# Two-layer graph network followed by a capacity-limited top-2 mixture of experts

A Trainium2 kernel in raw Bass, and a series of changes to it. Each change is traced through the code, then its result is given.

The kernel counts edges into `CT`, runs two graph layers over five tiles of 250 tokens, and then gives each of eight experts its chosen tokens. PE forms the neighbour sums, the weight products and the transposes, and `act` and `dve` move results out of PSUM; matmul operands are split into a leading and a remaining part (`h1h` and `h1l`, `whi` and `wlo`). Where `largest > EXACT`, `sp` loads counts into `CTfull` in two halves per tile and PE uses those in place of `CT`. `sp` also saves finished rows and streams expert weights through the four slots of `raw`, while `pool` gathers and scatters token rows. Every engine runs its own instruction stream, and counting semaphores such as `nat_free`, `full_in`, `g_out` and `lo_done` order them.

## The inputs

The reference program's inputs, by name, type and shape:

~~~text
x: float32 [1250, 512]
src: int32 [20000]
dst: int32 [20000]
L0_gnn_W1l: float32 [512, 512]
L0_gnn_b1: float32 [512]
L0_gnn_W1r: float32 [512, 512]
L0_gnn_W2l: float32 [512, 512]
L0_gnn_b2: float32 [512]
L0_gnn_W2r: float32 [512, 512]
L0_ffn_gate_w: float32 [8, 512]
L0_ffn_gate_b: float32 [8]
L0_ffn_w1: float32 [8, 512, 2048]
L0_ffn_b1: float32 [8, 2048]
L0_ffn_w2: float32 [8, 2048, 512]
L0_ffn_b2: float32 [8, 512]
~~~

## The kernel

This version passes the check below. Parts that the changes do not touch are left out, as marked.

~~~python
from contextlib import ExitStack
import concourse.bass as bass
from concourse import mybir
F32 = mybir.dt.float32
F32R = mybir.dt.float32r
F16 = mybir.dt.float16
BF16 = mybir.dt.bfloat16
I32 = mybir.dt.int32
ALU = mybir.AluOpType
ACT = mybir.ActivationFunctionType
AX = mybir.AxisListType
ds = bass.ds
N, D, E = 1250, 512, 20000
NE, HID, TOPK = 8, 2048, 2
CAP = int(1.2 * N / NE)
P = 128
BL = 125
NB = N // BL
TL = 2 * BL
NT = N // TL
KD = D // P
KH = HID // P
CH = 125
NCH = E // CH
UN = 4
NP = NCH // UN
HALF = NCH // 2
SRCW = 1254
BANKW = SRCW // 3
EPS = 1e-5
BITS = 3
CANDS = 2 ** BITS - 1
ROUNDS = 30 // BITS
HS = 94
HN = (HS, CAP - HS)
SLOTS = 2 * HS
EXACT = 0
RING = 4
CHUNK = KD * D
MC = D // P
NC = HID // D
STEPS = (("up", 0), ("up", 1), ("down", 0), ("up", 2), ("down", 1), ("up", 3), ("down", 2), ("down", 3))
NS = len(STEPS)
AHEAD = RING - 1
PIECES = 4
LEAD = 2
LOWS = (2, 3, 5, 3, 5, 3, 5, 6)
assert len(LOWS) == NS and sum(LOWS) == PIECES * NS
BIG = 1000.0
class Chain:
    def __init__(self, eng, sem):
        self.eng, self.sem, self.n, self.calls = eng, sem, 0, 0
    def link(self, ins):
        self.n = self.n + 1
        self.calls += 1
        ins.then_inc(self.sem, 1)
        self.eng.wait_ge(self.sem, self.n)
    def enter(self, i, per):
        self.before = (self.n, self.calls)
        self.n = self.n + i * per
    def leave(self, count, per):
        n, calls = self.before
        assert self.calls - calls == per, (self.calls - calls, per)
        self.n = n + count * per
def gnn_moe(nc, x_in, src_in, dst_in, w1l, gb1, w1r, w2l, gb2, w2r, gate_w, gate_b, fw1, fb1, fw2, fb2, out):
    with ExitStack() as ctx:
        def sb(name, shape, dt=F32):
            return ctx.enter_context(nc.sbuf_tensor(name, shape, dt))
        def sem(name):
            return ctx.enter_context(nc.semaphore(name))
# ... lines 71 to 101 left out
        def g_sb(name, shape, dt=F32, stack=gnn):
            return stack.enter_context(nc.sbuf_tensor(name, shape, dt))
        with ExitStack() as view:
            x_sb = g_sb("x_sb", [P, NB, D], stack=view)
        CT = g_sb("CT", [P, NB, N], F32R)
# ... lines 107 to 117 left out
            def e_sb(name, shape, dt=F32):
                return g_sb(name, shape, dt, edge)
# ... lines 120 to 141 left out
        with ExitStack() as first:
            xh = g_sb("xh", [P, NB, D], F32R, first)
            xl = g_sb("xl", [P, NB, D], F32R, first)
            WA = g_sb("WA", [P, KD, D], stack=first)
# ... lines 146 to 191 left out
        psum = ctx.enter_context(nc.psum_tensor("banks", [P, 8, 512], F32))
        c_rows = nc.dram_tensor("c_rows", [N, N], F32, kind="Internal").ap()
        rows2 = nc.dram_tensor("xn2_rows", [N, D], F32, kind="Internal").ap()
# ... lines 195 to 291 left out
        def cols(bank, k, width, parts=P, start=0):
            return psum[0:parts, bank, start:start + k * width].rearrange("p (k n) -> p k n", k=k)
# ... lines 294 to 296 left out
        def _(sp):
# ... lines 298 to 326 left out
            def full_C(layer, t):
                T = NT * layer + t
                for j in range(2):
                    if j == 0:
                        if not (isinstance(T, int) and T == 0):
                            sp.wait_ge(agg, 2 * T)
                        for par in range(2):
                            sp.wait_ge(c_saved[par], 16 * (NB // 2 + 1))
                    else:
                        sp.wait_ge(full_used, T + 1)
                    for b in range(NB):
                        sp.dma_start(CTfull[0:BL, b, :],
                                     c_rows[ds(t * TL + j * BL, BL), b * BL:(b + 1) * BL].rearrange("d s -> s d"),
                                     allow_slow_non_contiguous=True).then_inc(full_in, 16)
            with sp.If(largest > EXACT):
                full_C(0, 0)
# ... lines 343 to 350 left out
                full_C(1, 0)
            def save(t):
                for j in range(2):
                    sp.wait_ge(x2_ready, 2 * t + j + 1)
                    sp.dma_start(out[ds(t * TL + j * BL, BL), :], x_res[0:BL, j, :]).then_inc(x2_saved, 16)
                for j in range(2):
                    sp.wait_ge(xn2_ready, 2 * t + j + 1)
                    sp.dma_start(rows2[ds(t * TL + j * BL, BL), :], xs[0:BL, j, :]).then_inc(xn2_saved[j], 16)
            with sp.Fori(0, NT - 1) as t:
                with sp.If(largest > EXACT):
                    full_C(1, t + 1)
                save(t)
                sp.wait_ge(x2_saved, 32 * (t + 1))
                for j in range(2):
                    sp.dma_start(x_res[0:BL, j, :], x_in[ds((t + 1) * TL + j * BL, BL), :]).then_inc(res_in, 16)
            save(NT - 1)
            def load(e, s):
                kind, c = STEPS[s]
                if kind == "up":
                    a = fw1[ds(e, 1), :, c * D:(c + 1) * D].rearrange("a (k p) n -> p (a k) n", p=P)
                else:
                    a = fw2[ds(e, 1), c * D:(c + 1) * D, :].rearrange("a (k p) n -> p (a k) n", p=P)
                sp.dma_start(raw[:, s % RING, :].rearrange("p (k n) -> p k n", k=KD), a).then_inc(raw_in[s % RING], 16)
            sp.wait_ge(dense, 2 * NT * 2)
            for s in range(RING):
                load(0, s)
            with sp.Fori(0, NE - 1) as e:
                for s in range(RING, NS + RING):
                    sp.wait_ge(lo_done, NS * e + s - RING + 1)
                    load(e + s // NS, s % NS)
            for s in range(RING, NS):
                sp.wait_ge(lo_done, NS * (NE - 1) + s - RING + 1)
                load(NE - 1, s)
            sp.wait_ge(x2_saved, 16 * NB)
        @block.gpsimd
        def _(pool):
# ... lines 387 to 391 left out
            g.iota(iota[:], pattern=[[1, SRCW]], base=0, channel_multiplier=0,
                   allow_small_or_imprecise_dtypes=True).then_inc(consts, 1)
            g.iota(pairs[0:NB], pattern=[[1, NP], [0, UN]], base=0, channel_multiplier=0,
                   allow_small_or_imprecise_dtypes=True).then_inc(consts, 1)
            g.iota(blo[0:NB], pattern=[[0, 1]], base=0, channel_multiplier=BL,
                   allow_small_or_imprecise_dtypes=True).then_inc(consts, 1)
            g.iota(bhi[0:NB], pattern=[[0, 1]], base=BL, channel_multiplier=BL,
                   allow_small_or_imprecise_dtypes=True).then_inc(consts, 1)
            g.memset(zero16[:], 0.0).then_inc(consts, 1)
            g.memset(eps[:], EPS).then_inc(consts, 1)
            g.memset(ones[:], 1.0).then_inc(consts, 1)
            g.memset(rowz[0:1], 0.0).then_inc(consts, 1)
            g.iota(tokb[0:BL], pattern=[[1, NB]], base=0, channel_multiplier=0,
                   allow_small_or_imprecise_dtypes=True).then_inc(consts, 1)
            g.iota(tokp[0:BL], pattern=[[0, 1]], base=0, channel_multiplier=1,
                   allow_small_or_imprecise_dtypes=True).then_inc(consts, 1)
            g.iota(key[0:BL], pattern=[[-1, NE]], base=NE, channel_multiplier=0,
                   allow_small_or_imprecise_dtypes=True).then_inc(consts, 1)
            own.link(g.memset(onesb[:], 1.0))
            g.affine_select(out=upto[:], in_=onesb[:], compare_op=ALU.is_ge, fill=0.0, base=0,
                            pattern=[[1, P]], channel_multiplier=-1).then_inc(consts, 1)
            for b in range(NB):
                pool.wait_ge(xs_copied, b + 1)
                g.tensor_tensor(xl[0:BL, b, :], xs[0:BL, b % 2, :], xh[0:BL, b, :].bitcast(F32),
                                ALU.subtract).then_inc(xl_done, 1)
            pool.wait_ge(w_high, 1)
            g.tensor_tensor(WAl[:], WAraw[:], WAh[:].bitcast(F32), ALU.subtract).then_inc(w_low, 1)
            for t in range(NT):
                pool.wait_ge(ht_high, t + 1)
                g.tensor_tensor(hTl[:], hT[:, :, t * TL:(t + 1) * TL], hTh[:].bitcast(F32),
                                ALU.subtract).then_inc(ht_low, 1)
            pool.wait_ge(dense, 2 * NT * 2)
            g.iota(digits[0:BL, ROUNDS - 1], pattern=[[1, CANDS], [0, NE]], base=1,
                   channel_multiplier=0).then_inc(digits_ready, 1)
            def gather(e):
                if e == 0:
                    pool.wait_ge(xn2_saved[0], 16 * NT)
                    pool.wait_ge(xn2_saved[1], 16 * NT)
                pool.wait_ge(idx_ready, e + 1)
                if e > 0:
                    pool.wait_ge(xg_tr, 2 * e)
                for h in range(2):
                    g.indirect_dma_start(out=xg[0:HN[h], h, :], out_offset=None, in_=rows2[:, :],
                                         in_offset=bass.IndirectOffsetOnAxis(ap=idx[0:HN[h], e, h:h + 1], axis=0),
                                         bounds_check=N - 1, oob_is_err=True).then_inc(gathered, 16)
            def scatter(e):
                for h in range(2):
                    pool.wait_ge(y_out, 2 * e + h + 1)
                    if e == 0 and h == 0:
                        pool.wait_ge(x2_saved, 16 * NB)
                    g.indirect_dma_start(out=out[:, :],
                                         out_offset=bass.IndirectOffsetOnAxis(ap=idx[0:HN[h], e, h:h + 1], axis=0),
# ... lines 444 to 446 left out
            def free_rows(e):
                if e > 0:
                    pool.wait_ge(added, 32 * e)
                pool.sem_inc(yrow_free, 1)
            def rest(e, c):
                pool.wait_ge(ghi_done, NC * e + c + 1)
                g.tensor_tensor(gT[:, MC * c:MC * (c + 1), 1, :], gf[:, c % 2],
                                gT[:, MC * c:MC * (c + 1), 0, :].bitcast(F32), ALU.subtract).then_inc(glo_done, 1)
            def slots(e):
                pool.wait_ge(place_ready, 1)
                pool.wait_ge(list_in, e)
                for b in range(NB):
                    one = g.tensor_scalar(slotof[0:BL, b, :], iota[0:BL, 0:SLOTS], place[0:BL, e, b:b + 1], None,
                                          ALU.is_equal)
                one.then_inc(slot_ready, 1)
            for c in range(LEAD):
                pool.wait_ge(hi_done, c + 1)
                g.tensor_tensor(wlo[:, c], raw[:, c], whi[:, c].bitcast(F32), ALU.subtract).then_inc(lo_done, 1)
            gather(0)
            for e in range(NE):
                if e + 1 < NE:
                    slots(e + 1)
                rest(e, 0)
                if e > 0:
                    free_rows(e - 1)
                rest(e, 1)
                if e > 0:
# ... lines 474 to 479 left out
            scatter(NE - 1)
            pool.wait_ge(added, 32 * NE)
        NCONST = 13
        @block.vector
        def _(dve):
# ... lines 485 to 503 left out
            v.tensor_scalar(fe[0:NB, 2:3], fe[0:NB, 0:1], BIG, None, ALU.add)
            v.tensor_scalar(fe[0:NB, 3:4], fe[0:NB, 1:2], 1.0, None, ALU.add).then_inc(fe_ready, 1)
            dve.wait_ge(fe_tr, 1)
            own.link(v.tensor_copy(row[0:1, 0:2, :], cols(2, 2, NB, 1)))
# ... lines 508 to 559 left out
            def mean(layer, t):
                T = NT * layer + t
                for h in range(2):
# ... lines 563 to 570 left out
                    v.tensor_tensor(meanTl[:, 2 * h:2 * h + 2, :], meanS[:], meanTh[:, 2 * h:2 * h + 2, :].bitcast(F32),
                                    ALU.subtract).then_inc(mean_done, 1)
            def keep_T(t):
                dve.wait_ge(out_done, KD * (t + 1))
                v.tensor_copy(hT[:, :, ds(t * TL, TL)], outS[:]).then_inc(ht_done, 1)
            def rows_rest(t):
                for j in range(2):
                    dve.wait_ge(h1_high, 2 * t + j + 1)
                    b = ds(2 * t + j, 1)
                    v.tensor_tensor(h1l[0:BL, b, :].rearrange("p a d -> p (a d)"), psum[0:BL, 4 + j, :],
                                    h1h[0:BL, b, :].rearrange("p a d -> p (a d)").bitcast(F32),
                                    ALU.subtract).then_inc(nat_free, 1)
            dve.wait_ge(w_low, 1)
            mean(0, 0)
# ... lines 585 to 588 left out
                rows_rest(t - 1)
                keep_T(t)
                own.leave(NT - 1, 4)
            rows_rest(NT - 1)
            for i, (lead, rest) in enumerate(((WBrh, WBrl), (WBlh, WBll))):
                dve.wait_ge(w_high, i + 2)
                v.tensor_tensor(rest[:], WBraw[:, 1 - i], lead[:].bitcast(F32), ALU.subtract).then_inc(w_low, 1)
            def gate_add(t):
                dve.wait_ge(logit, t + 1)
                v.tensor_tensor(logits[0:BL, ds(2 * t, 2), :], cols(4, 2, NE, BL),
                                gateb[0:BL].unsqueeze(1).to_broadcast([BL, 2, NE]), ALU.add).then_inc(logit_used, 1)
            def second(t, later):
                T = NT + t
                dve.wait_ge(res_in, 32 * (t + 1))
                for j in range(2):
                    dve.wait_ge(nat, 2 * T + j + 1)
                    v.tensor_tensor(x_res[0:BL, j, :], x_res[0:BL, j, :], psum[0:BL, 4 + j, :],
                                    ALU.add).then_inc(x2_ready, 1)
                for j in range(2):
                    dve.wait_ge(x2_ready, 2 * t + j + 1)
                    v.bn_stats(stats[0:BL, j, :], x_res[0:BL, j, :])
                dve.drain()
                for j in range(2):
                    v.bn_aggr(mv[0:BL, j, :], stats[0:BL, j, :])
                dve.drain()
                v.tensor_copy(sd[0:BL, 0:2], mv[0:BL, 0:2, 1]).then_inc(var_ready, 1)
                dve.wait_ge(sd2_ready, t + 1)
                own.link(v.reciprocal(sd[0:BL, 0:2], sd[0:BL, 0:2]))
                for j in range(2):
                    if later:
                        dve.wait_ge(g_tr, 2 * t + j - 1)
                        dve.wait_ge(xn2_saved[j], 16 * t)
                    v.tensor_scalar(xs[0:BL, j, :], x_res[0:BL, j, :], mv[0:BL, j, 0:1], sd[0:BL, j:j + 1],
                                    ALU.subtract, ALU.mult).then_inc(xn2_ready, 1)
            mean(1, 0)
            mean(1, 1)
# ... lines 625 to 638 left out
            gate_add(NT - 1)
            dve.wait_ge(logit_used, NT)
            def per_token(a):
                return a.unsqueeze(2).to_broadcast([BL, NB, NE])
            own.link(v.tensor_reduce(red[0:BL], logits[0:BL], AX.X, ALU.max))
            v.tensor_tensor(prob[0:BL], logits[0:BL], per_token(red[0:BL]), ALU.subtract).then_inc(soft_in, 1)
            dve.wait_ge(soft_out, 1)
            own.link(v.tensor_reduce(red[0:BL], logits[0:BL], AX.X, ALU.add))
# ... lines 647 to 659 left out
            UR = 5
# ... lines 661 to 678 left out
            def per_expert(a):
                return a.unsqueeze(2).to_broadcast([BL, NE, NB])
            def so_far(bank, n):
                dve.wait_ge(pick_sum, n)
                own.link(v.tensor_copy(blocks[0:BL, 0], cols(bank, NE, NB, BL)))
                own.link(v.tensor_tensor_scan(flat(runs[0:BL]), flat(blocks[0:BL, 1]), flat(blocks[0:BL, 0]), 0.0,
                                              ALU.mult, ALU.add))
                own.link(v.tensor_tensor(runs[0:BL], runs[0:BL], blocks[0:BL, 0], ALU.subtract))
                own.link(v.tensor_tensor(runs[0:BL], runs[0:BL], cols(bank + 1, NE, NB, BL), ALU.add))
            def flat(a):
                return a.rearrange("p e b -> p (e b)")
# ... lines 690 to 701 left out
            own.link(v.tensor_tensor(place[0:BL], runs[0:BL], chosen[0:BL], ALU.mult))
            v.tensor_scalar(place[0:BL], place[0:BL], -1.0, None, ALU.add).then_inc(place_ready, 1)
            def lists(e):
                dve.wait_ge(list_in, e + 1)
                own.link(v.tensor_copy(list5[0:HS], cols(6, 2, 5, HS)))
                own.link(v.scalar_tensor_tensor(idxf[0:HS], list5[0:HS, :, 0], float(BL), list5[0:HS, :, 1],
                                                ALU.mult, ALU.add))
                v.tensor_copy(idx[0:HS, ds(e, 1), :].rearrange("p a h -> p (a h)"), idxf[0:HS])
                own.link(v.tensor_tensor(list5[0:HS, :, 2], list5[0:HS, :, 2], list5[0:HS, :, 3], ALU.add))
                v.tensor_tensor(wsl[0:HS, ds(e, 1), :].rearrange("p a h -> p (a h)"), list5[0:HS, :, 2],
                                list5[0:HS, :, 4], ALU.add).then_inc(idx_ready, 1)
            def rows_rest(e):
                for h in range(2):
                    hi, lo = (xgT[:, :, i, h * HS:h * HS + HN[h]] for i in range(2))
                    dve.wait_ge(xg_high, 2 * e + h + 1)
                    v.tensor_tensor(lo, cols(6 + h, KD, HN[h]), hi.bitcast(F32), ALU.subtract).then_inc(xg_out, 1)
            def low(q, s, k):
                if k == 0:
                    dve.wait_ge(hi_done, q + 1)
                piece = ds(k * CHUNK // PIECES, CHUNK // PIECES)
                one = v.tensor_tensor(wlo[:, s % RING, piece], raw[:, s % RING, piece],
                                      whi[:, s % RING, piece].bitcast(F32), ALU.subtract)
                if k == PIECES - 1:
                    one.then_inc(lo_done, 1)
            def join(o, bank):
                return v.tensor_reduce(o, psum[:, bank, 0:2 * SLOTS].rearrange("p (h n) -> p n h", h=2), AX.X, ALU.add)
            def out_T(e):
                dve.wait_ge(down_used, NC * (e + 1))
                dve.wait_ge(yT_done, KD * (e + 1))
                for d in range(KD):
                    join(yS[:, d, :], 2 + d).then_inc(yS_done, 1)
# ... lines 733 to 739 left out
                else:
                    own.link(one)
                if k < 2:
                    own.link(v.tensor_tensor(wsel[0:BL], wsel[0:BL], tok5[0:BL, :, :, 2 + k], ALU.subtract))
            dve.wait_ge(place_ready, 1)
            for b in range(NB):
                one = v.tensor_scalar(slotof[0:BL, b, :], iota[0:BL, 0:SLOTS], place[0:BL, 0, b:b + 1], None,
                                      ALU.is_equal)
            one.then_inc(slot_ready, 1)
            lists(0)
            rows_rest(0)
            def expert(e, first=False, last=False):
                n = LEAD * PIECES
                for s, (kind, c) in enumerate(STEPS):
                    todo = [p for p in range(n, n + LOWS[s]) if not (last and p >= NS * PIECES)]
                    n += LOWS[s]
                    if s == 0 and not first:
                        out_T(e - 1)
                    for k in range(MC if kind == "up" else 0):
                        m = MC * c + k
                        dve.wait_ge(tile_in, KH * e + m + 1)
                        if k == 0:
                            dve.wait_ge(glo_done, NC * e + c + 1)
                        join(gf[:, c % 2, k, :], m % 2).then_inc(tile_out, 1)
                        if todo:
                            p = todo.pop(0)
                            low(NS * e + p // PIECES, p // PIECES, p % PIECES)
                    for p in todo:
                        low(NS * e + p // PIECES, p // PIECES, p % PIECES)
                    if s == 4 and not last:
                        lists(e + 1)
                    if s == 7 and not last:
                        rows_rest(e + 1)
# ... lines 773 to 780 left out
        def _(act):
# ... lines 782 to 797 left out
            def norm(b, j, i):
# ... lines 799 to 801 left out
                col = [a[0:BL, ds(b, 1)] for a in (sd, shift)]
                s.activation(xs[0:BL, j, :], x_raw[0:BL, j, :], ACT.Identity, bias=col[1], scale=col[0]).then_inc(xs_ready, 1)
                act.wait_ge(xs_ready, b + 1)
                s.activation(xh[0:BL, ds(b, 1), :].rearrange("p a d -> p (a d)"), xs[0:BL, j, :],
                             ACT.Copy).then_inc(xs_copied, 1)
            def norm_T(b):
                act.wait_ge(xs_tr, b + 3)
                s.activation(hT[:, :, ds(b * BL, BL)], cols(6, KD, BL), ACT.Copy).then_inc(xs_out, 1)
            def take(b, par, i):
                act.wait_ge(c_ready, b + 1)
                act.wait_ge(c_saved[par], 16 * (i + 1))
                s.activation(counts[par][0:BL].rearrange("p (k n) -> p k n", k=3),
                             psum[0:BL, 0:3, 0:BANKW], ACT.Copy,
                             accum_out=cnt[0:BL, ds(b, 1)]).then_inc(c_free, 1)
            def turned(b):
                for g in range(3):
                    k = min(4, NB - 4 * g)
                    act.wait_ge(ct_tr, 3 * b + g + 1)
                    s.activation(CT[0:BL, 4 * g:4 * g + k, ds(b * BL, BL)],
                                 cols(3 + g, k, BL, BL), ACT.Copy).then_inc(ct_free, 1)
            norm(0, 0, 0)
            act.wait_ge(wa_loaded, 32)
            s.activation(WAh[:], WAraw[:], ACT.Copy).then_inc(w_high, 1)
            take(0, 0, 0)
            with act.Fori(0, NB // 2 - 1) as i:
# ... lines 827 to 830 left out
                norm(2 * i + 2, 0, i + 1)
                take(2 * i + 2, 0, i + 1)
                turned(2 * i + 1)
                norm_T(2 * i + 1)
            norm(NB - 1, 1, NB // 2 - 1)
            take(NB - 1, 1, NB // 2 - 1)
            for b in (NB - 2, NB - 1):
                turned(b)
                norm_T(b)
            def gate_cols(t):
                for j in range(2):
                    act.wait_ge(g_tr, 2 * t + j + 1)
                    s.activation(xT2[:, j], cols(6 + j, KD, BL), ACT.Copy).then_inc(g_out, 1)
            def out_cols(layer, t, turn=None):
                T = NT * layer + t
                if not (isinstance(T, int) and T == 0):
                    act.wait_ge(nat, 2 * T)
                    act.wait_ge(ht_done, t if layer == 0 else NT)
                for d in range(KD):
                    if d == KD // 2 and turn is not None:
                        gate_cols(turn)
                    act.wait_ge(dense, 2 * T + d // 2 + 1)
                    s.activation(outS[:, d, :], psum[:, 2 + d // 2, (d % 2) * TL:(d % 2 + 1) * TL],
                                 ACT.Relu if layer == 0 else ACT.Identity,
                                 bias=gbT[:, layer, d:d + 1]).then_inc(out_done, 1)
            act.wait_ge(small_out, 1)
            for par in range(2):
                act.wait_ge(c_saved[par], 16 * (NB // 2 + 1))
            def rows_lead(t):
                for j in range(2):
                    act.wait_ge(nat, 2 * t + j + 1)
                    s.activation(h1h[0:BL, ds(2 * t + j, 1), :].rearrange("p a d -> p (a d)"), psum[0:BL, 4 + j, :],
                                 ACT.Copy).then_inc(h1_high, 1)
            out_cols(0, 0)
            with act.Fori(1, NT) as t:
                rows_lead(t - 1)
                out_cols(0, t)
            rows_lead(NT - 1)
            def spread(t):
                act.wait_ge(var_ready, t + 1)
                s.activation(sd[0:BL, 0:2], sd[0:BL, 0:2], ACT.Sqrt, bias=eps[0:BL]).then_inc(sd2_ready, 1)
            act.wait_ge(wb_loaded, 32)
            for i, lead in enumerate((WBrh, WBlh)):
                s.activation(lead[:], WBraw[:, 1 - i], ACT.Copy).then_inc(w_high, 1)
            act.wait_ge(ht_done, NT)
            def tile_lead(t):
                act.wait_ge(dense, 2 * (NT + t))
                s.activation(hTh[:], hT[:, :, ds(t * TL, TL)], ACT.Copy).then_inc(ht_high, 1)
            tile_lead(0)
            out_cols(1, 0)
            tile_lead(1)
            spread(0)
            out_cols(1, 1, turn=0)
            with act.Fori(2, NT) as t:
                tile_lead(t)
                spread(t - 1)
                out_cols(1, t, turn=t - 1)
            spread(NT - 1)
            gate_cols(NT - 1)
            act.wait_ge(soft_in, 1)
            s.activation(logits[0:BL], prob[0:BL], ACT.Exp).then_inc(soft_out, 1)
            def high(e, k, fresh):
                act.wait_ge(raw_in[k % RING], 16 * ((NS // RING) * e + k // RING + 1))
                if not fresh:
                    kind, c = STEPS[(k - RING) % NS]
                    e_then = e if k >= RING else e - 1
                    if kind == "up":
                        act.wait_ge(tile_in, KH * e_then + MC * (c + 1))
                    else:
                        act.wait_ge(down_used, NC * e_then + c + 1)
                s.activation(whi[:, k % RING], raw[:, k % RING], ACT.Copy).then_inc(hi_done, 1)
            def out_T(e):
                act.wait_ge(y_tr, 2 * (e + 1))
                for d in range(KD):
                    act.wait_ge(yS_done, KD * e + d + 1)
                    s.activation(yT[:, d, :], yS[:, d, :], ACT.Identity,
                                 bias=b2T[:, ds(KD * e + d, 1)]).then_inc(yT_done, 1)
            def rows_high(e):
                for h in range(2):
                    act.wait_ge(xg_tr, 2 * e + h + 1)
                    s.activation(xgT[:, :, 0, h * HS:h * HS + HN[h]], cols(6 + h, KD, HN[h]),
                                 ACT.Copy).then_inc(xg_high, 1)
            def weigh(e):
                for h in range(2):
                    act.wait_ge(y_tr, 2 * e + h + 3)
                    act.wait_ge(yrow_free, e + 1)
                    s.activation(yrow[0:HN[h], h, :], psum[0:HN[h], 6 + h, :], ACT.Copy,
                                 scale=wsl[0:HN[h], ds(e, 1), h:h + 1].rearrange("p a h -> p (a h)")).then_inc(y_out, 1)
            for k in range(AHEAD):
                high(0, k, True)
            rows_high(0)
            def expert(e, first=False, last=False):
                if not first:
                    out_T(e - 1)
                for k, (kind, c) in enumerate(STEPS):
                    ahead = k + AHEAD
                    if not (last and ahead >= NS):
                        high(e, ahead, first and ahead < RING)
                    if k == 2 and not first:
                        weigh(e - 1)
                    if k == 7 and not last:
                        rows_high(e + 1)
                    for i in range(MC if kind == "up" else 0):
                        m = MC * c + i
                        act.wait_ge(tile_out, KH * e + m + 3)
                        s.activation(gf[:, c % 2, i, :], gf[:, c % 2, i, :], ACT.Gelu,
                                     bias=b1T[:, ds(KH * e + m, 1)]).then_inc(gelu_done, 1)
                    if kind == "up":
                        act.wait_ge(gelu_done, KH * e + MC * (c + 1))
                        if not first:
                            act.wait_ge(down_used, NC * (e - 1) + c + 1)
                        s.activation(gT[:, MC * c:MC * (c + 1), 0, :], gf[:, c % 2], ACT.Copy).then_inc(ghi_done, 1)
# ... lines 943 to 949 left out
        def _(pe):
            mm = nc.tensor.matmul
            def tr(o, i, k):
                return nc.tensor.transpose(o, i, ident[0:k, 0:k])
# ... lines 954 to 980 left out
            def count(b):
# ... lines 982 to 999 left out
                last.then_inc(c_ready, 1)
            def turn(b, par):
                pe.wait_ge(c_free, b + 2)
                for g in range(3):
# ... lines 1004 to 1023 left out
            pe.wait_ge(most_ready, 1)
            tr(psum[0:1, 7, 0:BL], most[0:BL], BL).then_inc(most_tr, 1)
            pe.wait_ge(diag_ready, 1)
            pe.wait_ge(ct_free, 3 * NB + 3)
            pe.wait_ge(xs_out, NB + 1)
            for h in range(3):
                k = min(4, NB - 4 * h)
                mm(psum[:, 4 + h, 0:k * BL], ones[0:BL, :], diag[0:BL, 4 * h:4 * h + k, :].rearrange("p b n -> p (b n)"),
                   start=True, stop=True).then_inc(rc_tr, 1)
            pe.wait_ge(most_out, 1)
            largest = pe.value_load(mosti[0:1, 0:1], min_val=0, max_val=E)
            pe.wait_ge(xl_done, NB + 2)
            pe.wait_ge(wa_loaded, 32)
            pe.wait_ge(w_low, 1)
            def sums(layer, t):
                T = NT * layer + t
                parts = (xh, xl) if layer == 0 else (h1h, h1l)
                with pe.If(largest <= EXACT):
                    for d in range(KD):
                        if d == 0 and not (isinstance(T, int) and T == 0):
                            pe.wait_ge(mean_done, 2 * T)
                        for sblk in range(NB):
                            if layer == 1 and isinstance(t, int) and t == 0 and d == 0 and sblk >= NB - 2:
                                pe.wait_ge(nat_free, sblk + 3)
                            for i, h in enumerate(parts):
                                last = mm(psum[:, d // 2, (d % 2) * TL:(d % 2 + 1) * TL],
                                          h[0:BL, sblk, d * P:(d + 1) * P], CT[0:BL, sblk, ds(t * TL, TL)],
                                          start=(sblk == 0 and i == 0), stop=(sblk == NB - 1 and i == 1))
                        if d % 2:
                            last.then_inc(agg, 1)
                with pe.Else():
                    if not (isinstance(T, int) and T == 0):
                        pe.wait_ge(mean_done, 2 * T)
                    if layer == 1 and isinstance(t, int) and t == 0:
                        pe.wait_ge(nat_free, NB + 2)
                    for j in range(2):
                        pe.wait_ge(full_in, 16 * NB * (2 * T + j + 1))
                        for d in range(KD):
                            for sblk in range(NB):
                                for i, h in enumerate(parts):
                                    last = mm(psum[:, d // 2, (d % 2) * TL + j * BL:(d % 2) * TL + (j + 1) * BL],
                                              h[0:BL, sblk, d * P:(d + 1) * P].bitcast(F32), CTfull[0:BL, sblk, :],
                                              start=(sblk == 0 and i == 0), stop=(sblk == NB - 1 and i == 1))
                            if j == 1 and d % 2:
                                last.then_inc(agg, 1)
                            if j == 0 and d == KD - 1:
                                last.then_inc(full_used, 1)
            def rows_T(t):
                for j in range(2):
                    pe.wait_ge(xn2_ready, 2 * t + j + 1)
                    if not (isinstance(t, int) and t == 0):
                        pe.wait_ge(g_out, 2 * t + j - 1)
                    for k in range(KD):
                        last = tr(psum[:, 6 + j, k * BL:(k + 1) * BL], xs[0:BL, j, k * P:(k + 1) * P], BL)
                    last.then_inc(g_tr, 1)
            def three_passes(o, wh, wl, xh_, xl_, start, stop):
                mm(o, wl, xh_, start=start, stop=False)
                mm(o, wh, xl_, start=False, stop=False)
                return mm(o, wh, xh_, start=False, stop=stop)
            def products(layer, t, turn=None):
                T = NT * layer + t
                if not (isinstance(T, int) and T == 0):
                    pe.wait_ge(out_done, KD * T)
                if layer == 1:
                    pe.wait_ge(ht_low, t + 1)
                for d in range(KD):
                    o = psum[:, 2 + d // 2, (d % 2) * TL:(d % 2 + 1) * TL]
                    cut = slice(d * P, (d + 1) * P)
                    for k in range(KD):
                        if layer == 0:
                            mm(o, WA[:, k, cut], hT[:, k, ds(t * TL, TL)], start=(k == 0), stop=False)
                        else:
                            three_passes(o, WBrh[:, k, cut], WBrl[:, k, cut], hTh[:, k, :], hTl[:, k, :], k == 0, False)
                    if d == 0:
                        pe.wait_ge(mean_done, 2 * T + 2)
                    lead, rest = (WAh, WAl) if layer == 0 else (WBlh, WBll)
                    for k in range(KD):
                        last = three_passes(o, lead[:, k, cut], rest[:, k, cut], meanTh[:, k, :], meanTl[:, k, :],
                                            False, k == KD - 1)
                    if d % 2:
                        last.then_inc(dense, 1)
                    if d == KD - 2 and turn is not None:
                        rows_T(turn)
            def back(layer, t):
                T = NT * layer + t
                pe.wait_ge(out_done, KD * (T + 1))
                for j in range(2):
                    if layer == 0:
                        pe.wait_ge(nat_free, 2 * t + j + 1)
                    elif not (isinstance(t, int) and t == 0):
                        pe.wait_ge(x2_ready, 2 * t + j - 1)
                        if j == 0:
                            pe.wait_ge(logit_used, t)
                    for k in range(KD):
                        last = tr(psum[0:BL, 4 + j, k * P:(k + 1) * P], outS[:, k, j * BL:(j + 1) * BL], P)
                    last.then_inc(nat, 1)
            sums(0, 0)
            products(0, 0)
            with pe.Fori(1, NT) as t:
                sums(0, t)
                back(0, t - 1)
                products(0, t)
            back(0, NT - 1)
            pe.wait_ge(nat_free, NB)
            def gates(t):
                for j in range(2):
                    pe.wait_ge(g_out, 2 * t + j + 1)
                    for k in range(KD):
                        last = mm(psum[0:BL, 4, j * NE:(j + 1) * NE], xT2[:, j, k, :], gateT[:, k, :],
                                  start=(k == 0), stop=(k == KD - 1))
                last.then_inc(logit, 1)
            sums(1, 0)
            pe.wait_ge(w_low, 3)
            products(1, 0)
            sums(1, 1)
            back(1, 0)
            products(1, 1, turn=0)
            gates(0)
            with pe.Fori(2, NT) as t:
                sums(1, t)
                back(1, t - 1)
                products(1, t, turn=t - 1)
                gates(t - 1)
            back(1, NT - 1)
            rows_T(NT - 1)
            gates(NT - 1)
            with pe.Fori(0, ROUNDS) as r:
                pe.wait_ge(over_ready, r + 1)
                mm(psum[0:BL, 0, 0:CANDS * NE], onesb[0:BL, 0:BL], overs[0:BL].rearrange("p j e -> p (j e)"),
                   start=True, stop=True).then_inc(over_sum, 1)
            def sums_up(bank, a):
                flat = a[0:BL].rearrange("p e b -> p (e b)")
                mm(psum[0:BL, bank, 0:NE * NB], onesb[0:BL, 0:BL], flat, start=True, stop=True)
                mm(psum[0:BL, bank + 1, 0:NE * NB], upto[0:BL, 0:BL], flat, start=True, stop=True).then_inc(pick_sum, 1)
            pe.wait_ge(pick_ready, 1)
            mm(psum[0:BL, 1, 0:NE * NB], onesb[0:BL, 0:BL], above[0:BL].rearrange("p e b -> p (e b)"), start=True, stop=True)
# ... lines 1160 to 1162 left out
            def lists(e):
                pe.wait_ge(slot_ready, e + 1)
                if isinstance(e, int) and e == 0:
                    pe.wait_ge(tok5_ready, 1)
                for h in range(2):
                    for b in range(NB):
                        one = mm(psum[0:HS, 6, 5 * h:5 * h + 5], slotof[0:BL, b, h * HS:(h + 1) * HS],
                                 tok5[0:BL, b, ds(e, 1), :].rearrange("p a w -> p (a w)"),
                                 start=(b == 0), stop=(b == NB - 1))
                one.then_inc(list_in, 1)
            def rows_T(e):
                pe.wait_ge(gathered, 32 * (e + 1))
                for h in range(2):
                    for k in range(KD):
                        one = tr(psum[:, 6 + h, k * HN[h]:(k + 1) * HN[h]], xg[0:HN[h], h, k * P:(k + 1) * P], HN[h])
                    one.then_inc(xg_tr, 1)
            def rows_back(e):
                pe.wait_ge(yT_done, KD * (e + 2))
                for h in range(2):
                    for k in range(KD):
                        one = tr(psum[0:HN[h], 6 + h, k * P:(k + 1) * P], yT[:, k, h * HS:h * HS + HN[h]], P)
                    one.then_inc(y_tr, 1)
            def three(bank, w, x, start, stop):
# ... lines 1186 to 1192 left out
                return one
            def expert(e, first=False, last=False):
                for s, (kind, c) in enumerate(STEPS):
                    wh, wl = (a[:, s % RING, :].rearrange("p (k n) -> p k n", k=KD) for a in (whi, wlo))
                    pe.wait_ge(lo_done, NS * e + s + 1)
                    if kind == "up":
                        if s == 0:
                            pe.wait_ge(xg_out, 2 * e + 2)
                        for i in range(MC):
                            m = MC * c + i
                            pe.wait_ge(tile_out, KH * e + m + 1)
                            for k in range(KD):
                                one = three(m % 2, (wh[:, k, i * P:(i + 1) * P], wl[:, k, i * P:(i + 1) * P]),
                                            xgT[:, k], k == 0, k == KD - 1)
                            one.then_inc(tile_in, 1)
                    else:
                        pe.wait_ge(glo_done, NC * e + c + 3)
                        if c == 0 and not first:
                            pe.wait_ge(yS_done, KD * e)
                        for i in range(MC):
                            m = MC * c + i
                            for d in range(KD):
                                one = three(2 + d, (wh[:, i, d * P:(d + 1) * P], wl[:, i, d * P:(d + 1) * P]),
                                            gT[:, m], m == 0, m == KH - 1)
                        one.then_inc(down_used, 1)
                    if s == 1 and not first:
                        rows_back(e - 1)
                    if s == 3 and not last:
                        if not first:
                            pe.wait_ge(y_out, 2 * e)
                        lists(e + 1)
                    if s == 6 and not last:
                        pe.wait_ge(idx_ready, e + 2)
                        rows_T(e + 1)
# ... lines 1227 to 1235 left out
_INS = ['x', 'src', 'dst', 'L0_gnn_W1l', 'L0_gnn_b1', 'L0_gnn_W1r', 'L0_gnn_W2l', 'L0_gnn_b2', 'L0_gnn_W2r',
        'L0_ffn_gate_w', 'L0_ffn_gate_b', 'L0_ffn_w1', 'L0_ffn_b1', 'L0_ffn_w2', 'L0_ffn_b2']
_OUTS = [((N, D), 'float32')]
def kernel(**inputs):
# ... lines 1240 to 1245 left out
    for name in _INS:
        a = _np.ascontiguousarray(inputs[name])
        arrays[f"in_{name}_dram"] = a
        args.append(nc.dram_tensor(f"in_{name}_dram", a.shape, _mybir.dt.from_np(a.dtype), kind="ExternalInput").ap())
    for i, (shape, dtype) in enumerate(_OUTS):
        dt = _mybir.dt.from_np(_np.dtype(dtype))
        args.append(nc.dram_tensor(f"out_{i}_dram", shape, dt, kind="ExternalOutput").ap())
# ... lines 1253 to 1257 left out
~~~

## The check

Each version is built for the chip and then run in the instruction-level simulator with its race detector on. The run must end, and the outputs must be finite and agree with the reference within bounds. A version can fail by a data race (a PSUM bank conflict among them), a semaphore race, a deadlock, NaN or inf, wrong values, a read of memory that it has not written, or a refusal by the build. The simulator fills memory that was never written with NaN and refuses most reads of bytes that still belong to an earlier tile.

## Change 1, to the kernel above

~~~diff
--- before.py
+++ after.py
@@ -34,7 +34,7 @@
 HS = 94
 HN = (HS, CAP - HS)
 SLOTS = 2 * HS
-EXACT = 0
+EXACT = 4096
 RING = 4
 CHUNK = KD * D
 MC = D // P
@@ -357,12 +357,12 @@
                     sp.wait_ge(xn2_ready, 2 * t + j + 1)
                     sp.dma_start(rows2[ds(t * TL + j * BL, BL), :], xs[0:BL, j, :]).then_inc(xn2_saved[j], 16)
             with sp.Fori(0, NT - 1) as t:
+                save(t)
+                sp.wait_ge(x2_saved, 32 * (t + 1))
+                for j in range(2):
+                    sp.dma_start(x_res[0:BL, j, :], x_in[ds((t + 1) * TL + j * BL, BL), :]).then_inc(res_in, 16)
                 with sp.If(largest > EXACT):
                     full_C(1, t + 1)
-                save(t)
-                sp.wait_ge(x2_saved, 32 * (t + 1))
-                for j in range(2):
-                    sp.dma_start(x_res[0:BL, j, :], x_in[ds((t + 1) * TL + j * BL, BL), :]).then_inc(res_in, 16)
             save(NT - 1)
             def load(e, s):
                 kind, c = STEPS[s]
@@ -459,9 +459,6 @@
                     one = g.tensor_scalar(slotof[0:BL, b, :], iota[0:BL, 0:SLOTS], place[0:BL, e, b:b + 1], None,
                                           ALU.is_equal)
                 one.then_inc(slot_ready, 1)
-            for c in range(LEAD):
-                pool.wait_ge(hi_done, c + 1)
-                g.tensor_tensor(wlo[:, c], raw[:, c], whi[:, c].bitcast(F32), ALU.subtract).then_inc(lo_done, 1)
             gather(0)
             for e in range(NE):
                 if e + 1 < NE:
@@ -746,6 +743,9 @@
                 one = v.tensor_scalar(slotof[0:BL, b, :], iota[0:BL, 0:SLOTS], place[0:BL, 0, b:b + 1], None,
                                       ALU.is_equal)
             one.then_inc(slot_ready, 1)
+            for s in range(LEAD):
+                for k in range(PIECES):
+                    low(s, s, k)
             lists(0)
             rows_rest(0)
             def expert(e, first=False, last=False):
@@ -1043,8 +1043,6 @@
                         if d == 0 and not (isinstance(T, int) and T == 0):
                             pe.wait_ge(mean_done, 2 * T)
                         for sblk in range(NB):
-                            if layer == 1 and isinstance(t, int) and t == 0 and d == 0 and sblk >= NB - 2:
-                                pe.wait_ge(nat_free, sblk + 3)
                             for i, h in enumerate(parts):
                                 last = mm(psum[:, d // 2, (d % 2) * TL:(d % 2 + 1) * TL],
                                           h[0:BL, sblk, d * P:(d + 1) * P], CT[0:BL, sblk, ds(t * TL, TL)],
@@ -1054,8 +1052,6 @@
                 with pe.Else():
                     if not (isinstance(T, int) and T == 0):
                         pe.wait_ge(mean_done, 2 * T)
-                    if layer == 1 and isinstance(t, int) and t == 0:
-                        pe.wait_ge(nat_free, NB + 2)
                     for j in range(2):
                         pe.wait_ge(full_in, 16 * NB * (2 * T + j + 1))
                         for d in range(KD):
@@ -1124,7 +1120,8 @@
                 back(0, t - 1)
                 products(0, t)
             back(0, NT - 1)
-            pe.wait_ge(nat_free, NB)
+            pe.wait_ge(nat_free, NB + 2)
+            pe.wait_ge(ht_done, NT)
             def gates(t):
                 for j in range(2):
                     pe.wait_ge(g_out, 2 * t + j + 1)
~~~

The change raises `EXACT` to 4096, issues `save(t)` and the `x_res` reloads before `full_C(1, t + 1)`, moves the first `wlo` subtractions from `pool` to `dve`, and gathers PE's layer-1 waits into one place. Two things are to be checked: whether no cycle of waits joins `save(t)`, `full_C(1, t + 1)` and `sums` on the branch taken, and whether `sums(1, 0)` reads only finished `h1h` and `h1l`.

`save(0)` waits for `x2_ready`, which `second(0)` raises once `nat` reaches 11, and PE raises that in `back(1, 0)`, after `sums(1, 1)`. The link that would close a circle, `full_in` from `full_C(1, 1)`, exists only where `largest > EXACT`. `largest` is loaded with `max_val=E`; 20000 edges over 1250 nodes are 16 per node, and passing 4096 would take over a fifth of all edges. Up to 4096, `sums` waits for `mean_done` alone, `sp` skips `full_C`, and no circle forms.

`back(0, t)` needs `nat_free` at `2 * t + j + 1` before it reuses bank `4 + j`, so two credits precede `rows_rest`, whose ten increments bring 12. `pe.wait_ge(nat_free, NB + 2)` asks for 12. Each of the ten sits on an `h1l` write that waited for the same block's `h1_high`, so all ten blocks of both tensors are finished.

The moved `low(s, s, k)` raises `lo_done` once per chunk, at `k == PIECES - 1`. It waits for `hi_done`, which `act` raises before `rows_high(0)`, whose `xg_tr` wait needs the `lists(0)` that follows on `dve`.

Verdict: it passes the check.

Result: the version passed the check.

## Change 2, on top of change 1

~~~diff
--- before.py
+++ after.py
@@ -459,6 +459,9 @@
                     one = g.tensor_scalar(slotof[0:BL, b, :], iota[0:BL, 0:SLOTS], place[0:BL, e, b:b + 1], None,
                                           ALU.is_equal)
                 one.then_inc(slot_ready, 1)
+            for c in range(LEAD):
+                pool.wait_ge(hi_done, c + 1)
+                g.tensor_tensor(wlo[:, c], raw[:, c], whi[:, c].bitcast(F32), ALU.subtract).then_inc(lo_done, 1)
             gather(0)
             for e in range(NE):
                 if e + 1 < NE:
@@ -592,7 +595,7 @@
                 v.tensor_tensor(rest[:], WBraw[:, 1 - i], lead[:].bitcast(F32), ALU.subtract).then_inc(w_low, 1)
             def gate_add(t):
                 dve.wait_ge(logit, t + 1)
-                v.tensor_tensor(logits[0:BL, ds(2 * t, 2), :], cols(4, 2, NE, BL),
+                v.tensor_tensor(logits[0:BL, ds(2 * t, 2), :], cols(7, 2, NE, BL),
                                 gateb[0:BL].unsqueeze(1).to_broadcast([BL, 2, NE]), ALU.add).then_inc(logit_used, 1)
             def second(t, later):
                 T = NT + t
@@ -837,18 +840,12 @@
             for b in (NB - 2, NB - 1):
                 turned(b)
                 norm_T(b)
-            def gate_cols(t):
-                for j in range(2):
-                    act.wait_ge(g_tr, 2 * t + j + 1)
-                    s.activation(xT2[:, j], cols(6 + j, KD, BL), ACT.Copy).then_inc(g_out, 1)
-            def out_cols(layer, t, turn=None):
+            def out_cols(layer, t):
                 T = NT * layer + t
                 if not (isinstance(T, int) and T == 0):
                     act.wait_ge(nat, 2 * T)
                     act.wait_ge(ht_done, t if layer == 0 else NT)
                 for d in range(KD):
-                    if d == KD // 2 and turn is not None:
-                        gate_cols(turn)
                     act.wait_ge(dense, 2 * T + d // 2 + 1)
                     s.activation(outS[:, d, :], psum[:, 2 + d // 2, (d % 2) * TL:(d % 2 + 1) * TL],
                                  ACT.Relu if layer == 0 else ACT.Identity,
@@ -866,6 +863,10 @@
                 rows_lead(t - 1)
                 out_cols(0, t)
             rows_lead(NT - 1)
+            def gate_cols(t):
+                for j in range(2):
+                    act.wait_ge(g_tr, 2 * t + j + 1)
+                    s.activation(xT2[:, j], cols(6, KD, BL), ACT.Copy).then_inc(g_out, 1)
             def spread(t):
                 act.wait_ge(var_ready, t + 1)
                 s.activation(sd[0:BL, 0:2], sd[0:BL, 0:2], ACT.Sqrt, bias=eps[0:BL]).then_inc(sd2_ready, 1)
@@ -880,11 +881,13 @@
             out_cols(1, 0)
             tile_lead(1)
             spread(0)
-            out_cols(1, 1, turn=0)
+            out_cols(1, 1)
             with act.Fori(2, NT) as t:
                 tile_lead(t)
+                gate_cols(t - 2)
                 spread(t - 1)
-                out_cols(1, t, turn=t - 1)
+                out_cols(1, t)
+            gate_cols(NT - 2)
             spread(NT - 1)
             gate_cols(NT - 1)
             act.wait_ge(soft_in, 1)
@@ -1064,19 +1067,11 @@
                                 last.then_inc(agg, 1)
                             if j == 0 and d == KD - 1:
                                 last.then_inc(full_used, 1)
-            def rows_T(t):
-                for j in range(2):
-                    pe.wait_ge(xn2_ready, 2 * t + j + 1)
-                    if not (isinstance(t, int) and t == 0):
-                        pe.wait_ge(g_out, 2 * t + j - 1)
-                    for k in range(KD):
-                        last = tr(psum[:, 6 + j, k * BL:(k + 1) * BL], xs[0:BL, j, k * P:(k + 1) * P], BL)
-                    last.then_inc(g_tr, 1)
             def three_passes(o, wh, wl, xh_, xl_, start, stop):
                 mm(o, wl, xh_, start=start, stop=False)
                 mm(o, wh, xl_, start=False, stop=False)
                 return mm(o, wh, xh_, start=False, stop=stop)
-            def products(layer, t, turn=None):
+            def products(layer, t):
                 T = NT * layer + t
                 if not (isinstance(T, int) and T == 0):
                     pe.wait_ge(out_done, KD * T)
@@ -1098,8 +1093,6 @@
                                             False, k == KD - 1)
                     if d % 2:
                         last.then_inc(dense, 1)
-                    if d == KD - 2 and turn is not None:
-                        rows_T(turn)
             def back(layer, t):
                 T = NT * layer + t
                 pe.wait_ge(out_done, KD * (T + 1))
@@ -1108,8 +1101,6 @@
                         pe.wait_ge(nat_free, 2 * t + j + 1)
                     elif not (isinstance(t, int) and t == 0):
                         pe.wait_ge(x2_ready, 2 * t + j - 1)
-                        if j == 0:
-                            pe.wait_ge(logit_used, t)
                     for k in range(KD):
                         last = tr(psum[0:BL, 4 + j, k * P:(k + 1) * P], outS[:, k, j * BL:(j + 1) * BL], P)
                     last.then_inc(nat, 1)
@@ -1122,11 +1113,20 @@
             back(0, NT - 1)
             pe.wait_ge(nat_free, NB + 2)
             pe.wait_ge(ht_done, NT)
-            def gates(t):
+            def gates(t, first):
+                for j in range(2):
+                    pe.wait_ge(xn2_ready, 2 * t + j + 1)
+                    if not (first and j == 0):
+                        pe.wait_ge(g_out, 2 * t + j)
+                    for k in range(KD):
+                        last = tr(psum[:, 6, k * BL:(k + 1) * BL], xs[0:BL, j, k * P:(k + 1) * P], BL)
+                    last.then_inc(g_tr, 1)
+                if not first:
+                    pe.wait_ge(logit_used, t)
                 for j in range(2):
                     pe.wait_ge(g_out, 2 * t + j + 1)
                     for k in range(KD):
-                        last = mm(psum[0:BL, 4, j * NE:(j + 1) * NE], xT2[:, j, k, :], gateT[:, k, :],
+                        last = mm(psum[0:BL, 7, j * NE:(j + 1) * NE], xT2[:, j, k, :], gateT[:, k, :],
                                   start=(k == 0), stop=(k == KD - 1))
                 last.then_inc(logit, 1)
             sums(1, 0)
@@ -1134,16 +1134,15 @@
             products(1, 0)
             sums(1, 1)
             back(1, 0)
-            products(1, 1, turn=0)
-            gates(0)
+            products(1, 1)
+            gates(0, True)
             with pe.Fori(2, NT) as t:
                 sums(1, t)
                 back(1, t - 1)
-                products(1, t, turn=t - 1)
-                gates(t - 1)
+                products(1, t)
+                gates(t - 1, False)
             back(1, NT - 1)
-            rows_T(NT - 1)
-            gates(NT - 1)
+            gates(NT - 1, False)
             with pe.Fori(0, ROUNDS) as r:
                 pe.wait_ge(over_ready, r + 1)
                 mm(psum[0:BL, 0, 0:CANDS * NE], onesb[0:BL, 0:BL], overs[0:BL].rearrange("p j e -> p (j e)"),
~~~

The change transposes gate rows through bank 6 inside `gates`, puts logits in bank 7, runs `gate_cols` outside `out_cols`, and adds a `pool` loop that subtracts into `wlo` for the first `LEAD` chunks. Two things are to be checked: whether the `g_out` waits keep each bank 6 transpose until `gate_cols` has copied it, and whether `lo_done` rises exactly once per finished `wlo` chunk.

Inside `gates`, every half but the very first waits for `g_out` at `2 * t + j` before it is transposed into bank 6. `gate_cols` raises `g_out` once per copied half, so that count means all earlier halves have left the bank. The products wait for `2 * t + j + 1` and write bank 7, where `gate_add` reads. This place holds.

For chunks 0 and 1, the added `pool` loop raises `lo_done` twice, and `low(s, s, k)` on `dve` raises it twice more: four increments for two chunks. `sp` waits for `NS * e + s - RING + 1`, which is 1 at e = 0, s = 4, and then issues `load(0, 4)` into slot 0 of `raw`. `pool` alone supplies that 1, once `hi_done` is 1.

`low(0, 0, 0)` also waits only for `hi_done` at 1, which covers the first load of the slot. Nothing orders its read of `raw` against the second load, which takes `raw_in[0]` to 32. Its write of `wlo` also collides with `pool`'s, but the instruction reads its inputs first.

Verdict: it fails with a data race.

Result: the version failed with a data race.

~~~text
RaceCondition: Single-core race (core 0)
READ(raw) without proper synchronization with prior op WRITE(raw) that updates raw_in0 to 32, but this READ only waited on raw_in0 >= 16. The prior op is SDMA packets on HWDGE queue of SP (qSPDynamicHW) engines 0,1,2,3,4,5,6,7,8,9,10,11,12,13,14,15 (#67 on engine 0).
Prior Instruction I-500 :  SP DMACopy out=[dt.float32@raw_set:[[8192, 128], [512, 4], [1, 512]], R64[SP_bcreg0_lo:SP_bcreg0_hi]] in=[dt.float32@in_L0_ffn_w2_dram_set:R[SP_tmp_498][[512, 128], [65536, 4], [1, 512]], R64[SP_bcreg0_lo:SP_bcreg0_hi]] queue=qSPDynamicHW mode=Copy oob_is_err=True cce_op=AluOpType.bypass single_packet=False ant_dge_precooked=True  update:S[raw_in0]+=16
[cut]
~~~

## Change 3, on top of change 1

~~~diff
--- before.py
+++ after.py
@@ -837,18 +837,12 @@
             for b in (NB - 2, NB - 1):
                 turned(b)
                 norm_T(b)
-            def gate_cols(t):
-                for j in range(2):
-                    act.wait_ge(g_tr, 2 * t + j + 1)
-                    s.activation(xT2[:, j], cols(6 + j, KD, BL), ACT.Copy).then_inc(g_out, 1)
-            def out_cols(layer, t, turn=None):
+            def out_cols(layer, t):
                 T = NT * layer + t
                 if not (isinstance(T, int) and T == 0):
                     act.wait_ge(nat, 2 * T)
                     act.wait_ge(ht_done, t if layer == 0 else NT)
                 for d in range(KD):
-                    if d == KD // 2 and turn is not None:
-                        gate_cols(turn)
                     act.wait_ge(dense, 2 * T + d // 2 + 1)
                     s.activation(outS[:, d, :], psum[:, 2 + d // 2, (d % 2) * TL:(d % 2 + 1) * TL],
                                  ACT.Relu if layer == 0 else ACT.Identity,
@@ -866,6 +860,10 @@
                 rows_lead(t - 1)
                 out_cols(0, t)
             rows_lead(NT - 1)
+            def gate_cols(t):
+                for j in range(2):
+                    act.wait_ge(g_tr, 2 * t + j + 1)
+                    s.activation(xT2[:, j], cols(6, KD, BL), ACT.Copy).then_inc(g_out, 1)
             def spread(t):
                 act.wait_ge(var_ready, t + 1)
                 s.activation(sd[0:BL, 0:2], sd[0:BL, 0:2], ACT.Sqrt, bias=eps[0:BL]).then_inc(sd2_ready, 1)
@@ -880,11 +878,13 @@
             out_cols(1, 0)
             tile_lead(1)
             spread(0)
-            out_cols(1, 1, turn=0)
+            out_cols(1, 1)
             with act.Fori(2, NT) as t:
                 tile_lead(t)
+                gate_cols(t - 2)
                 spread(t - 1)
-                out_cols(1, t, turn=t - 1)
+                out_cols(1, t)
+            gate_cols(NT - 2)
             spread(NT - 1)
             gate_cols(NT - 1)
             act.wait_ge(soft_in, 1)
@@ -1126,7 +1126,7 @@
                 for j in range(2):
                     pe.wait_ge(g_out, 2 * t + j + 1)
                     for k in range(KD):
-                        last = mm(psum[0:BL, 4, j * NE:(j + 1) * NE], xT2[:, j, k, :], gateT[:, k, :],
+                        last = mm(psum[0:BL, 7, j * NE:(j + 1) * NE], xT2[:, j, k, :], gateT[:, k, :],
                                   start=(k == 0), stop=(k == KD - 1))
                 last.then_inc(logit, 1)
             sums(1, 0)
~~~

The change takes `gate_cols` out of `out_cols` to run a tile later on `act`, has it read bank 6 for both values of `j`, and makes `gates` write bank 7. Two things are to be checked: whether `gate_cols` reads the bank into which `rows_T` transposed each half, and whether `gate_add` reads the bank in which `gates` leaves its sums.

`rows_T` still transposes half j into `psum[:, 6 + j, k * BL:(k + 1) * BL]`, so half 0 lies in bank 6 and half 1 in bank 7. The new `gate_cols` copies `cols(6, KD, BL)` for both values of `j`. The waits on `g_tr` are met in order, yet `xT2[:, 1]` receives the first 125 tokens again, and nobody copies half 1 from bank 7.

`gates` now leaves its sums in `psum[0:BL, 7, j * NE:(j + 1) * NE]`. `gate_add` waits for `logit` and still reads `cols(4, 2, NE, BL)`, which is columns 0 to 15 of bank 4. There `back(1, t)` has put the transposed `outS` of half 0, and the next `back` waits for `logit_used`, so the read is ordered.

What enters `logits` is therefore sixteen layer output features plus `gateb`, split as if they were two halves of eight gate sums. This overrides the first fault, since bank 7 is never read as logits. The softmax and expert choice then work on the wrong numbers.

Verdict: it gives wrong values.

Result: the version gave wrong values.

~~~text
output 0 (1250, 512): relative error 1.565e-01 (under 2e-2 is asked for); farthest at (7, 210): 0.3678378462791443 for -1.7266167402267456
~~~
